# A change to a kernel

A Trainium2 kernel in raw Bass for eight cores. Each change is traced through the code before it is run; then its result is given, and at the end why.

## The inputs

The reference program's inputs, by name, type and shape, before any split over the cores:

~~~text
L0_attn_x: float32 [8, 2048, 2048]
L0_attn_w_project: float32 [6144, 2048]
L0_attn_w_out: float32 [2048, 2048]
L0_ffn_base_w: float32 [2048, 2048]
L0_ffn_base_b: float32 [2048]
L0_ffn_router_w: float32 [8, 2048]
L0_ffn_router_b: float32 [8]
L0_ffn_lora_A: float32 [8, 2048, 16]
L0_ffn_lora_B: float32 [8, 16, 2048]
L1_attn_rms_w: float32 [2048]
L1_attn_A_w: float32 [2048, 2048]
L1_attn_A_b: float32 [2048]
L1_attn_B_w: float32 [2048, 2048]
L1_attn_Ca_w: float32 [2048, 2048]
L1_attn_Cb_w: float32 [2048, 2048]
L1_attn_D_w: float32 [2048, 2048]
L1_attn_out_w: float32 [2048, 2048]
L1_attn_out_b: float32 [2048]
L1_ffn_gate_up_packed: int32 [11264, 256]
L1_ffn_gate_up_scales: float16 [16, 11264]
L1_ffn_down_packed: int32 [2048, 704]
L1_ffn_down_scales: float16 [44, 2048]
~~~

## The kernel

This version passes the check below. Parts that the changes do not touch are left out, as marked.

~~~python
import numpy as np
import ml_dtypes
import concourse.bass as bass
import concourse.mybir as mybir
from concourse.bass_utils import run_bass_kernel_spmd
F32 = mybir.dt.float32
BF16 = mybir.dt.bfloat16
F16 = mybir.dt.float16
I16 = mybir.dt.int16
U16 = mybir.dt.uint16
U32 = mybir.dt.uint32
AL = mybir.AluOpType
# ... lines 13 to 15 left out
D = 2048
T = 2048
TH = 1024
NCH = 16
NH = 16
# ... lines 21 to 23 left out
IH = 5632
GUO = 11264
NGC = 44
# ... lines 27 to 74 left out
class KB:
    def __init__(self, nc):
# ... lines 77 to 82 left out
        base = (nc.sbuf_base + 31) // 32 * 32
# ... lines 84 to 86 left out
    def sem(self, name):
        if name not in self.sems:
            g = self.nc.semaphore(name)
            h = g.__enter__()
            self._semctx.append(g)
            self.sems[name] = h
            self.cnt[name] = 0
        return self.sems[name]
    def inc(self, instr, name, k=1):
        instr.then_inc(self.sem(name), k)
        self.cnt[name] += k
        if k >= 16 and k % 16 == 0:
            self.dma_sems.add(name)
        return self.cnt[name]
    def n(self, name):
        self.sem(name)
        return self.cnt[name]
    def w(self, eng, name, val):
        if val > 0:
            eng.wait_ge(self.sem(name), val)
    def dinc(self, instr, name, idx, k=16):
        self.inc(instr, f"{name}_{idx % 2}", k)
    def dw(self, eng, name, idx, k=16):
        eng.wait_ge(self.sem(f"{name}_{idx % 2}"), k * (idx // 2 + 1))
    def dwfull(self, eng, name, total0, total1):
        self.w(eng, f"{name}_0", total0)
        self.w(eng, f"{name}_1", total1)
    def vop(self, instr, name="vch"):
        return self.inc(instr, name, 1)
    def vwait(self, eng, name="vch"):
        self.w(eng, name, self.n(name))
    def sb(self, name, shape, dt):
        nb = 1
        for s in shape[1:]:
            nb *= s
        nb *= _DTSIZE[dt]
        nb = (nb + 31) // 32 * 32
        for idx, (lo, hi) in enumerate(self.freelist):
            if hi - lo >= nb:
                self.freelist[idx] = (lo + nb, hi)
                if lo + nb == hi:
                    self.freelist.pop(idx)
                self.live[name] = (lo, lo + nb)
                used = sum(b - a for (a, b) in (v for v in self.live.values()))
                self.hwm = max(self.hwm, used)
                return self.nc.alloc_sbuf_tensor_at(name, shape, dt, offset=lo)
        raise MemoryError(f"arena OOM for {name} need {nb} free={self.freelist}")
# ... lines 134 to 145 left out
    def ps(self, name, shape, dt=F32):
        g = self.nc.psum_tensor(name, shape, dt)
# ... lines 148 to 153 stand in the diff
        self.units = [("gu", wb, sl) for wb in range(4) for sl in range(22)] + \
                     [("dn", wb, sl) for wb in range(11) for sl in range(4)]
        self.nu = len(self.units)
        self.ld_i = self.vec_i = self.st_i = 0
        self.ins = ins
        self.scr = scr
# ... lines 160 to 164 left out
    def _src(self, u):
        kind, wb, sl = u
        if kind == "gu":
            return (self.ins["gu16"][wb, :, sl * 512:(sl + 1) * 512],
                    self.ins["gusc"][wb, :, sl * 512:(sl + 1) * 512])
        return (self.ins["dn16"][wb, :, sl * 512:(sl + 1) * 512],
                self.ins["dnsc"][wb, :, sl * 512:(sl + 1) * 512])
    def pump_sync(self, eng, n, lag=2):
        kb = self.kb
        for _ in range(n):
            progressed = False
            while self.st_i < self.nu and (self.st_i <= self.ld_i - lag or self.ld_i >= self.nu):
                self._store(eng)
                progressed = True
            if self.ld_i < self.nu:
                i = self.ld_i
                kb.w(eng, "dq_v", (i - 1) * 2)
                pk_src, sc_src = self._src(self.units[i])
                kb.dinc(eng.dma_start(out=self.pk[i % 2][:], in_=pk_src), "dq_ld", i)
                kb.dinc(eng.dma_start(out=self.sc[i % 2][:], in_=sc_src), "dq_ld", i)
                self.ld_i += 1
                progressed = True
            if not progressed:
# ... lines 188 to 206 stand in the diff
        for _ in range(n):
            if self.vec_i >= self.nu:
                return
            i = self.vec_i
            kb.dw(v, "dq_ld", i, 32)
            words = self.pk[i % 2][:].bitcast(U32)
            S = self.sc[i % 2]
            for p in range(2):
                kb.w(v, "dq_v", 2 * i + p)
                for q in range(2):
                    jp = 2 * p + q
                    if jp < 3:
                        kb.vop(v.tensor_scalar(self.mag[q][:], words, 9 - 4 * jp, 0x0E000E00,
                                               AL.logical_shift_left, AL.bitwise_and))
                        kb.vop(v.tensor_scalar(self.sgn[q][:], words, 12 - 4 * jp, 0x80008000,
                                               AL.logical_shift_left, AL.bitwise_and))
                    else:
                        kb.vop(v.tensor_scalar(self.mag[q][:], words, 3, 0x0E000E00,
                                               AL.logical_shift_right, AL.bitwise_and))
                        kb.vop(v.tensor_single_scalar(self.sgn[q][:], words, 0x80008000, AL.bitwise_and))
                base = kb.n("vch") - 4
                for q in range(2):
# ... lines 229 to 235 stand in the diff
                    w = v.tensor_tensor(ob, self.mag[q][:].bitcast(F16), S[:], AL.mult)
                    if q == 0:
# ... lines 238 to 255 left out
ATT_NEXP = [1 if all(qs == 0 for (_, qs, _) in rec) else len(rec) for (_, rec) in ATT_GROUPS]
ATT_CUMEXP = np.cumsum(ATT_NEXP).tolist()
ATT_QLAST = {}
for _gi, (_qq, _) in enumerate(ATT_GROUPS):
# ... lines 260 to 267 stand in the diff
    total = 12 * 16 + 4
    first_of_block = [gi for gi in range(ATT_NG) if gi == 0 or ATT_GROUPS[gi - 1][0] != ATT_GROUPS[gi][0]]
# ... lines 270 to 272 left out
    for k, gi in enumerate(rest):
        out[gi] = left * (k + 1) // len(rest) - left * k // len(rest)
    steps = []
    for n, (kind, b) in enumerate(ITEMS):
# ... lines 277 to 282 left out
    for gi in range(ATT_NG):
# ... lines 284 to 292 left out
    for n, (kind, b) in enumerate(ROUTER):
# ... lines 294 to 306 left out
def build_program(upto=99):
    nc = bass.Bass("TRN2", target_bir_lowering=False)
    ins = {}
    ins["xT"] = nc.dram_tensor("xT", [D, T], F32, kind="ExternalInput").ap()
    ins["xtok"] = nc.dram_tensor("xtok", [T, D], F32, kind="ExternalInput").ap()
    ins["wqkv"] = nc.dram_tensor("wqkv", [NH, NCH, 128, 384], F32, kind="ExternalInput").ap()
    for nm in ["woT", "baseT", "OwT", "AwT", "BwT", "CawT", "CbwT", "DwT"]:
        ins[nm] = nc.dram_tensor(nm, [NCH, 128, NCH * 128], F32, kind="ExternalInput").ap()
    for nm, shape in [("base_b", [128, NCH]), ("A_b", [128, NCH]), ("out_b", [128, NCH]),
                      ("rms_w", [128, NCH]), ("routerT", [128, NCH * EE]),
                      ("router_b", [EE, 1]), ("aallT", [128, NCH * ER]), ("ballT", [ER, D])]:
        ins[nm] = nc.dram_tensor(nm, shape, F32, kind="ExternalInput").ap()
    ins["gu16"] = nc.dram_tensor("gu16", [4, 128, GUO], I16, kind="ExternalInput").ap()
    ins["gusc"] = nc.dram_tensor("gusc", [4, 128, GUO], F16, kind="ExternalInput").ap()
    ins["dn16"] = nc.dram_tensor("dn16", [11, 128, D], I16, kind="ExternalInput").ap()
    ins["dnsc"] = nc.dram_tensor("dnsc", [11, 128, D], F16, kind="ExternalInput").ap()
    out = nc.dram_tensor("x2T", [D, T], F32, kind="ExternalOutput").ap()
    scr = {
# ... lines 325 to 332 stand in the diff
    negtri_np = np.where(np.arange(128)[:, None] <= np.arange(128)[None, :], 0.0, -1e9).astype(BF).view(np.uint16)
    emap_np = np.zeros((EE, ER), BF)
# ... lines 335 to 340 left out
    kb = KB(nc)
    sb, free = kb.sb, kb.free
# ... lines 343 to 350 left out
    CN2K = sb("CN2K", [128, 1], F32)
    BBH = sb("BBH", [128, NCH], F32)
    OBH = sb("OBH", [128, NCH], F32)
    ABH = sb("ABH", [128, NCH], F32)
# ... lines 355 to 361 left out
    dq = DQ(kb, ins, scr)
    blockg = nc.Block()
    block = blockg.__enter__()
    @block.gpsimd
    def _(g):
        for tile, val in [(ONESF, 1.0), (ONESB, 1.0), (CEXPS, RSQ_HD),
                          (CEXPB, EXP_BIAS), (CN2K, 1.0 / D)]:
            kb.inc(g.memset(tile[:], val), "inim", 1)
        for dst, src in [(BBH[:], ins["base_b"]), (OBH[:], ins["out_b"]),
                         (ABH[:], ins["A_b"]), (RWH[:], ins["rms_w"]),
                         (RBH[:], ins["router_b"]), (BAL[:], ins["ballT"]),
                         (AAL[:], ins["aallT"]), (RTW[:], ins["routerT"])]:
            kb.inc(g.dma_start(out=dst, in_=src), "ini", 16)
        kb.inc(g.dma_start(out=IDENT[:].bitcast(U16), in_=c_ident.ap()), "ini", 16)
        kb.inc(g.dma_start(out=IDENTF[:], in_=c_identf.ap()), "ini", 16)
        kb.inc(g.dma_start(out=NEGT[:].bitcast(U16), in_=c_neg.ap()), "ini", 16)
        kb.inc(g.dma_start(out=EMAP[:].bitcast(U16), in_=c_emap.ap()), "ini", 16)
    INI = kb.n("ini")
    INIM = kb.n("inim")
    QT = [sb(f"QT{i}", [128, T], BF16) for i in range(2)]
    KT = [sb(f"KT{i}", [128, T], BF16) for i in range(2)]
    VTF = [sb(f"VTF{i}", [128, T], BF16) for i in range(2)]
    VX = [sb(f"VX{i}", [128, 512], BF16) for i in range(2)]
# ... lines 385 to 390 left out
    p_hi = kb.ps("p_hi", [128, 2048], F32)
    p_m1 = p_hi[:, 0:512]
    p_m2 = p_hi[:, 512:1024]
    p_tr = p_hi[:, 1024:1536].bitcast(BF16)
    p_st = p_hi[:, 1536:2048]
# ... lines 396 to 399 left out
    def xt_bank(tt, half):
        k = (tt % 2) * 2 + half
# ... lines 402 to 444 stand in the diff
        t.wait_ge(kb.sem("ini"), INI)
        t.wait_ge(kb.sem("inim"), INIM)
        for tt in range(NCH + 4):
            if tt < NCH:
                t.wait_ge(kb.sem("xnk"), tt + 1)
                for half in range(2):
                    kb.w(t, "xte", 2 * (tt - 2) + half + 1)
                    for j in range(8):
                        c = half * 8 + j
                        i = t.transpose(xt_bank(tt, half)[:, j * 128:(j + 1) * 128],
# ... lines 455 to 464 stand in the diff
            for half in range(2):
                s.wait_ge(kb.sem("xth"), 2 * tt + half + 1)
                kb.inc(s.activation(xn_block(tt, half),
                                    xt_bank(tt, half).rearrange("p (c t) -> p c t", t=128), AF.Copy), "xte", 1)
        for tt in range(NCH):
            s.wait_ge(kb.sem("rcv"), tt + 1)
            kb.inc(s.activation(RST[tt % 2][:, 0:1], RST[tt % 2][:, 1:2], AF.Sqrt), "rst", 1)
# ... lines 472 to 481 stand in the diff
            kb.w(sync, "xnk", tt - 2)
            kb.inc(sync.dma_start(out=XTK[tt % 3][:], in_=ins["xtok"][tt * 128:(tt + 1) * 128, :]),
                   f"xtl_{tt % 3}", 16)
        dq.pump_sync(sync, 2, lag=99)
        dq.pump_sync(sync, 4)
    @block.vector
    def _(v):
        def stats(tt):
# ... lines 490 to 497 left out
            kb.vop(v.tensor_scalar(RST[tt % 2][:, 0:1], STM[tt % 2][:, 1:2], 1e-5, None, AL.add, AL.bypass))
            kb.vwait(v)
            kb.inc(v.reciprocal(RST[tt % 2][:, 1:2], RST[tt % 2][:, 0:1]), "rcv", 1)
        def normalise(tt):
            v.wait_ge(kb.sem("rst"), tt + 1)
            kb.w(v, "xth", 2 * (tt - 1))
            kb.inc(v.tensor_scalar(XNK[tt % 2][:], XTK[tt % 3][:], STM[tt % 2][:, 0:1], RST[tt % 2][:, 0:1],
                                   AL.subtract, AL.mult), "xnk", 1)
        for tt in range(NCH):
            stats(tt)
# ... lines 508 to 514 stand in the diff
        EB = [sb(f"EB{i}", [128, 1024], BF16) for i in range(2)]
        RD = sb("RD", [128, 512], F32)
        free("QT0", "KT0", "VTF0", "VX0", "VX1", "WQH0", "WQH1")
# ... lines 518 to 528 left out
        def per_token(col):
# ... lines 530 to 536 left out
        def router_step(t, n, c):
            kind, b = ROUTER[n]
            if c <= 0:
                if n < 2:
                    t.wait_ge(kb.sem("qe"), 16 * NH)
# ... lines 542 to 583 left out
        def top2_gates(v):
# ... lines 585 to 591 left out
            kb.vop(v.scalar_tensor_tensor(LGT[:], LGT[:], -1e9, LGD[:], AL.mult, AL.add))
# ... lines 593 to 595 left out
            kb.vop(v.tensor_tensor(by_token(LGT), by_token(LGD), per_token(m2), AL.is_ge))
            kb.vwait(v)
            v.wait_ge(kb.sem("gex"), 1)
            kb.vop(v.tensor_tensor(LGT[:], LGT[:], EL8[:], AL.mult))
# ... lines 600 to 603 left out
            kb.vwait(v)
            kb.inc(v.tensor_tensor(by_token(G2D), by_token(LGT), per_token(inv), AL.mult), "gts", 1)
        @block.gpsimd
# ... lines 607 to 613 stand in the diff
                    kb.dinc(g.dma_start(out=dst, in_=src), "wq", h, 16)
        @block.tensor
        def _(t):
# ... lines 617 to 623 stand in the diff
                def s_group(gi):
                    qq, rec = ATT_GROUPS[gi]
                    if gi >= 2:
                        t.wait_ge(kb.sem("exf"), base_exp + ATT_CUMEXP[gi - 2])
                    elif h > 0:
                        t.wait_ge(kb.sem("exf"), base_exp)
                    half = (gi % 2) * 1024
                    for kti, (kt, qs, dg) in enumerate(rec):
                        lo = half + kti * 512 + qs
                        i = t.matmul(p_big[:, lo: half + (kti + 1) * 512],
                                     KT[h % 2][:, kt * 128:(kt + 1) * 128],
                                     QT[h % 2][:, qq * 512 + qs:(qq + 1) * 512],
                                     start=True, stop=(dg is None))
                        if dg is not None:
                            i = t.matmul(p_big[:, lo:lo + 128], IDENT[:], NEGT[:], start=False, stop=True)
                    kb.inc(i, "sgr", 1)
                def do_group(gi):
# ... lines 641 to 647 stand in the diff
                    for kti, (kt, qs, dg) in enumerate(rec):
                        st = first and kti == 0
# ... lines 650 to 653 left out
                        i = t.matmul(p_m1[:, qs:512], VTF[h % 2][:, kt * 128:(kt + 1) * 128],
                                     EB[gi % 2][:, kti * 512 + qs:(kti + 1) * 512],
                                     start=st, stop=last)
                    kb.inc(i, "oco", 1)
                for gi in range(ATT_NG):
# ... lines 659 to 668 stand in the diff
            for n, c in RFILL[ATT_NG]:
                router_step(t, n, c)
        @block.scalar
        def _(s):
            s.wait_ge(kb.sem("ini"), INI)
            s.wait_ge(kb.sem("inim"), INIM)
            for h in range(NH):
                base_exp = h * ATT_TOTEXP
                base_grp = h * ATT_NG
                for gi, (qq, rec) in enumerate(ATT_GROUPS):
# ... lines 679 to 686 left out
                    else:
                        for kti, (kt, qs, dg) in enumerate(rec):
                            i = s.activation(EB[gi % 2][:, kti * 512 + qs:(kti + 1) * 512],
# ... lines 690 to 700 stand in the diff
        def _(v):
            for h in range(NH):
# ... lines 703 to 705 left out
                for gi in range(ATT_NG + 1):
                    if gi in BLOCK_END:
# ... lines 708 to 712 left out
                        i = v.scalar_tensor_tensor(OA[:, h * T + qq * 512:h * T + (qq + 1) * 512],
                                                   p_m1, 1.0, RD[:], AL.mult, AL.mult)
# ... lines 715 to 723 left out
        def _(sync):
            dq.pump_sync(sync, 58)
    if upto >= 2:
# ... lines 727 to 747 left out
        def _(g):
            for oc in range(NCH):
                if oc < 2:
                    g.wait_ge(kb.sem("qp"), 16 * NH)
                else:
                    kb.w(g, "ept", 2 * (oc - 1))
                kb.inc(g.dma_start(out=WPA[oc % 2][:], in_=ins["baseT"][oc]), f"wp2_{oc % 2}", 16)
                kb.inc(g.dma_start(out=WPB[oc % 2][:], in_=ins["woT"][oc]), f"wp2_{oc % 2}", 16)
        @block.tensor
        def _(t):
            t.wait_ge(kb.sem("exf"), NH * ATT_TOTEXP)
            for oc in range(NCH):
                kb.dw(t, "wp2", oc, 32)
                for th in range(2):
# ... lines 762 to 771 left out
                    if oc == 0:
                        t.wait_ge(kb.sem("oan"), 4 * (NH - 1) + 2 * th + 2)
# ... lines 774 to 791 left out
        def _(sync):
            for hc in range(32):
                if hc < 2:
                    sync.wait_ge(kb.sem("oco"), NH * ATT_NG)
                    sync.wait_ge(kb.sem("oan"), 4 * NH)
                    sync.wait_ge(kb.sem("rev"), len(ROUTER))
                else:
                    kb.w(sync, "epv", hc - 1)
                kb.dinc(sync.dma_start(out=XB[hc % 2][:], in_=xsrc(hc)), "xl2", hc)
                if hc % 4 != 2:
                    dq.pump_sync(sync, 1)
# ... lines 803 to 807 left out
        def _(s):
            def mean(th):
                s.wait_ge(kb.sem("c3t"), 2 * th + 1)
                s.wait_ge(kb.sem("epv"), 31 + th)
                kb.inc(s.activation(MU[th][:], sum_banks(th, 0), AF.Identity, scale=CN2K[:, 0:1]), "c3s", 1)
            for hc in range(32):
                if hc == 31:
                    mean(0)
                    s.wait_ge(kb.sem("c3v"), 1)
                    kb.inc(s.activation(S1A[0][:], S1A[0][:], AF.Sqrt), "c3s", 1)
                s.wait_ge(kb.sem("epv"), hc + 1)
                kb.w(s, "f3", 2 * hc)
                kb.inc(s.activation(SQT[:], X1B[hc % 2][:], AF.Square), "sq3", 1)
                kb.dinc(s.dma_start(out=x1src(hc), in_=X1B[hc % 2][:]), "x1s", hc)
            mean(1)
            s.wait_ge(kb.sem("c3v"), 2)
            kb.inc(s.activation(S1A[1][:], S1A[1][:], AF.Sqrt), "c3s", 1)
# ... lines 825 to 836 left out
        def _(v):
# ... lines 838 to 861 left out
    if upto >= 3:
# ... lines 863 to 866 left out
        AA = sb("AA", [128, T], F32)
        UU = sb("UU", [128, T], F32)
        YT = [sb(f"YT{c}", [128, T], BF16) for c in range(8)]
# ... lines 870 to 882 left out
        def _(v):
            v.wait_ge(kb.sem("ept"), 32)
            for k in range(NCH):
                z_step(v, k)
            variance(v, 1)
        @block.sync
        def _(sync):
            sync.wait_ge(kb.sem("ept"), 32)
            sync.wait_ge(kb.sem("epv"), 32)
            sync.wait_ge(kb.sem("f3"), 64)
            kb.dwfull(sync, "x1s", 256, 256)
            for k in range(32):
                kb.w(sync, "p3z", k - NXL + 1)
                kb.inc(sync.dma_start(out=X1R[k % NXL][:], in_=x1src(2 * (k % NCH) + k // NCH)),
                       f"xl3_{k % NXL}", 16)
            dq.pump_sync(sync, 24)
    if upto >= 4:
        free("TRZ0", "TRZ1", "S1A0", "S1A1", *[f"X1R{i}" for i in range(3, NXL)])
        YT += [sb(f"YT{c}", [128, T], BF16) for c in range(8, NCH)]
        WKEYS = ["CawT", "CbwT", "AwT", "DwT", "BwT"]
# ... lines 903 to 921 left out
        def _(g):
            g.wait_ge(kb.sem("ept"), 32)
            g.wait_ge(kb.sem("epv"), 32)
            g.wait_ge(kb.sem("f3"), 64)
            kb.dwfull(g, "x1s", 256, 256)
            for r in range(6 * NCH):
                src = ins[WKEYS[r % 5]][r // 5] if r < 5 * NCH else ins["OwT"][r - 5 * NCH]
                if r >= NRING:
                    p = r - NRING
                    g.wait_ge(kb.sem("p4t"), (FIDX[(p // 5, p % 5, 1)] if p < 5 * NCH else 2 * p + 1) + 1)
                kb.inc(g.dma_start(out=WR[r % NRING][:], in_=src), f"wr_{r % NRING}", 16)
        @block.tensor
        def _(t):
            for f, (nn, w, th) in enumerate(FILLS):
                r = 5 * nn + w
                t.wait_ge(kb.sem(f"wr_{r % NRING}"), 16 * (r // NRING + 1))
                wait_slot(t, f)
                dst = fill_slot(f)
                for c in range(NCH):
                    if nn == 0 and w == 0:
                        t.wait_ge(kb.sem("p3z"), NCH * th + c + 1)
                    for s2 in range(2):
                        i = t.matmul(dst[:, s2 * 512:(s2 + 1) * 512],
                                     WR[r % NRING][:, c * 128:(c + 1) * 128],
                                     Z[:, c * T + th * TH + s2 * 512:c * T + th * TH + (s2 + 1) * 512],
                                     start=(c == 0), stop=(c == NCH - 1))
                kb.inc(i, "p4t", 1)
        @block.scalar
        def _(s):
            for nn, w, th in FILLS:
# ... lines 952 to 955 left out
                dst, func, kw = YT[nn], AF.Silu, {}
                if w == 2:
                    dst, func, kw = AA, AF.Sigmoid, {"bias": ABH[:, nn:nn + 1]}
                    kb.w(s, "scn", 2 * (nn - 1) + th + 1)
                elif w == 3:
                    dst, func = UU, AF.Sigmoid
# ... lines 962 to 964 left out
                if (nn, w, th) == (2, 3, 1):
                    for q in range(4):
                        part = S2A[q // 2][:, (q % 2) * 512:(q % 2 + 1) * 512]
# ... lines 968 to 970 left out
        def _(v):
# ... lines 972 to 977 left out
            def scan(nn, th):
                fl, sl = (nn, 4, th), hs(th)
# ... lines 980 to 993 left out
            def recip_rstd(v, th):
                kb.vop(v.tensor_scalar(S2A[th][:], S2A[th][:], 1e-5, None, AL.add, AL.bypass))
                kb.vwait(v)
                for q in range(2):
                    part = S2A[th][:, q * 512:(q + 1) * 512]
# ... lines 999 to 1007 left out
            for nn in range(1, NCH):
                gate(nn, 0)
                gate(nn, 1)
                dq.vec(v, 2)
# ... lines 1012 to 1015 left out
                dq.vec(v, 1)
        @block.sync
# ... lines 1018 to 1024 stand in the diff
             "dq_mag0", "dq_mag1", "dq_sgn0", "dq_sgn1")
        WG6 = [sb("WG60", [128, NCH * 256], BF16)]
        WGU6 = [sb("WGU60", [128, NCH * 256], BF16)]
        TR5 = sb("TR5", [128, TH], F32)
# ... lines 1029 to 1040 stand in the diff
            sync.wait_ge(kb.sem("dq_v"), 2 * dq.nu)
            sync.wait_ge(kb.sem("dq_st_0"), DQST)
            sync.wait_ge(kb.sem("dq_st_1"), DQST)
            load_gu(sync, 0)
        @block.tensor
        def _(t):
            for oc in range(NCH):
                r = 5 * NCH + oc
                t.wait_ge(kb.sem(f"wr_{r % NRING}"), 16 * (r // NRING + 1))
                for th in range(2):
                    f = 2 * r + th
                    wait_slot(t, f)
                    dst = fill_slot(f)
                    for c in range(NCH):
                        if oc == 0:
                            t.wait_ge(kb.sem("p4y"), 2 * c + th + 1)
                        for s2 in range(2):
                            i = t.matmul(dst[:, s2 * 512:(s2 + 1) * 512],
                                         WR[r % NRING][:, c * 128:(c + 1) * 128],
                                         YT[c][:, th * TH + s2 * 512:th * TH + (s2 + 1) * 512],
                                         start=(c == 0), stop=(c == NCH - 1))
                    kb.inc(i, "p4t", 1)
        @block.scalar
        def _(s):
            for hc in range(3):
                s.wait_ge(kb.sem("p3z"), 32)
                kb.inc(s.dma_start(out=X1R[hc][:], in_=x1src(hc)), f"xl5_{hc}", 16)
            for hc in range(32):
                c, th = hc // 2, hc % 2
                s.wait_ge(kb.sem("p5v"), hc + 1)
                kb.dinc(s.dma_start(out=scr["p1"].ap()[c * 128:(c + 1) * 128, th * TH:(th + 1) * TH],
                                    in_=P1S[hc % 2][:]), "p1st", hc)
                if hc + 3 < 32:
                    kb.inc(s.dma_start(out=X1R[hc % 3][:], in_=x1src(hc + 3)), f"xl5_{hc % 3}", 16)
        @block.vector
        def _(v):
# ... lines 1077 to 1086 left out
            v.wait_ge(kb.sem("dq_st_0"), DQST)
            v.wait_ge(kb.sem("dq_st_1"), DQST)
            norm(0)
            for hc in range(32):
# ... lines 1091 to 1097 left out
                kb.vop(v.scalar_tensor_tensor(P1S[hc % 2][:], fill_slot(NFILL + hc), OBH[:, oc:oc + 1],
                                              XN0[:, oc * T + th * TH:oc * T + (th + 1) * TH], AL.add, AL.add))
                kb.vwait(v)
                kb.inc(v.tensor_add(P1S[hc % 2][:], P1S[hc % 2][:], X1R[hc % 3][:]), "p5v", 1)
    if upto >= 6:
        free("P1S0", "P1S1", "TR5", "XB0", "XB1", "S2A0", "S2A1", "X1R0", "X1R1", "X1R2",
             *[f"YT{c}" for c in range(NCH)], *[f"WR{i}" for i in range(NRING)])
        WG6.append(sb("WG61", [128, NCH * 256], BF16))
        WGU6.append(sb("WGU61", [128, NCH * 256], BF16))
        XN1R = XN0
        HQ = sb("HQ", [128, NGC * 512], BF16)
        WD6 = [sb(f"WD6{i}", [128, 11 * 512], BF16) for i in range(2)]
        SG6 = [sb(f"SG6{i}", [128, 512], BF16) for i in range(2)]
        YF = sb("YF", [128, NCH * 512], BF16)
        SQ6 = sb("SQ6", [128, 512], F32)
        S2F = sb("S2F", [128, 512], F32)
# ... lines 1114 to 1119 stand in the diff
            sync.wait_ge(kb.sem("p4t"), 2 * 6 * NCH)
            for tq in range(4):
                for g2 in range(22):
                    li = tq * 22 + g2
                    if tq > 0 and 4 <= g2 <= 19:
                        sdc = g2 - 4
                        sli = (tq - 1) * 16 + sdc
                        sync.wait_ge(kb.sem("p6x2"), sli + 1)
                        kb.dinc(sync.dma_start(out=out[sdc * 128:(sdc + 1) * 128, (tq - 1) * 512:tq * 512],
                                               in_=X2B[sdc % 2][:]), "outs", sli)
                    if li >= 1:
                        kb.w(sync, "hqv", (li - 1) * 2)
                        load_gu(sync, li)
# ... lines 1133 to 1143 stand in the diff
            return BANKS[(tq + 1) % 2][og % 2]
        def up_bank(tq, og):
            return BANKS[(tq + 1) % 2][2 + og % 2]
        def down_bank(tq, dg, dc4):
            return BANKS[(tq + dg) % 2][dc4]
        def sum_bank(tq):
            return BANKS[(tq + 1) % 2][0]
        @block.tensor
        def _(t):
            t.wait_ge(kb.sem("p5n"), 32)
            t.wait_ge(kb.sem("p5v"), 2 * NCH - 2)
            for tq in range(4):
# ... lines 1156 to 1162 stand in the diff
                        kb.w(t, "hqv", gi6 - 1)
                        if tq > 0 and og == 0:
                            t.wait_ge(kb.sem("p6sq"), 16 * (tq - 1) + 12)
                        for c in range(NCH):
                            i = t.matmul(gate_bank(tq, og),
                                         WG6[li % 2][:, c * 256 + j * 128:c * 256 + (j + 1) * 128],
                                         XN1R[:, c * T + tb:c * T + tb + 512],
                                         start=(c == 0), stop=(c == NCH - 1))
                        kb.inc(i, "p6g", 1)
                        for c in range(NCH):
                            i = t.matmul(up_bank(tq, og),
                                         WGU6[li % 2][:, c * 256 + j * 128:c * 256 + (j + 1) * 128],
                                         XN1R[:, c * T + tb:c * T + tb + 512],
                                         start=(c == 0), stop=(c == NCH - 1))
                        kb.inc(i, "p6u", 1)
                        if tq > 0 and og == 1:
                            t.wait_ge(kb.sem("p6sf"), 16 * tq)
# ... lines 1180 to 1185 stand in the diff
                        if kq == 0:
                            t.wait_ge(kb.sem("hqv"), 44 * (tq + 1))
                            if di == 0:
                                t.wait_ge(kb.sem("p5v"), 2 * NCH)
                            if dg == 0:
                                kb.w(t, "p6v2", tq)
                            else:
                                kb.w(t, "p6sq", tq * 16 + (dg - 1) * 4)
                        for ch in range(11):
                            for dc4 in range(4):
                                i = t.matmul(down_bank(tq, dg, dc4),
                                             WD6[di % 2][:, ch * 512 + dc4 * 128:ch * 512 + dc4 * 128 + 128],
                                             HQ[:, (kq * 11 + ch) * 512:(kq * 11 + ch + 1) * 512],
                                             start=(kq == 0 and ch == 0), stop=(kq == 3 and ch == 10))
                        kb.inc(i, "p6dk", 1)
# ... lines 1201 to 1203 left out
        def _(s):
# ... lines 1205 to 1207 left out
            for tq in range(4):
                for og in range(44):
                    gi6 = tq * 44 + og
                    if tq > 0 and og % 2 == 0 and 8 <= og <= 38:
                        pli = (tq - 1) * 16 + (og - 4) // 2
                        pdc, ptq = pli % 16, pli // 16
                        kb.w(s, "p6x2", pli - 1)
                        kb.dinc(s.dma_start(out=P1B[pdc % 2][:],
                                            in_=scr["p1"].ap()[pdc * 128:(pdc + 1) * 128,
                                                               ptq * 512:(ptq + 1) * 512]),
                                "p1l6", pli)
                    if tq > 0 and og == 4:
                        s.wait_ge(kb.sem("p6v2"), tq)
                        kb.w(s, "p6x2", 16 * (tq - 1))
                        kb.inc(s.activation(GF[:], S2F[:], AF.Sqrt), "p6s2", 1)
# ... lines 1223 to 1233 stand in the diff
                        kb.inc(i, "p6ys", 1)
                        kb.w(s, "p6sf", fli)
                        i = s.activation(SQ6[:], down_bank(tq, dgi, dc4), AF.Square, scale=WSC)
                        kb.inc(i, "p6sq", 1)
# ... lines 1238 to 1249 stand in the diff
                dc, ltq = li % 16, li // 16
                kb.dw(v, "p1l6", li)
                if li >= 2:
                    kb.dw(v, "outs", li - 2)
                v.wait_ge(kb.sem("p6s2"), ltq + 1)
                kb.vwait(v)
                kb.vop(v.scalar_tensor_tensor(X2B[dc % 2][:], YF[:, dc * 512:(dc + 1) * 512], 1.0,
                                              GF[:], AL.mult, AL.mult))
                kb.vwait(v)
                i = v.tensor_add(X2B[dc % 2][:], X2B[dc % 2][:], P1B[dc % 2][:])
                kb.inc(i, "p6x2", 1)
            def rms(tq):
                v.wait_ge(kb.sem("p6st"), tq + 1)
                kb.vwait(v)
                kb.vop(v.tensor_scalar(S2F[:], sum_bank(tq), 1.0 / D, 1e-6, AL.mult, AL.add))
                kb.vwait(v)
                kb.inc(v.reciprocal(S2F[:], S2F[:]), "p6v2", 1)
            for tq in range(4):
                for og in range(44):
                    gi6 = tq * 44 + og
                    if og == 0 and tq > 0:
                        v.wait_ge(kb.sem("p6dk"), 16 * tq)
                    v.wait_ge(kb.sem("p6gs"), gi6 + 1)
                    v.wait_ge(kb.sem("p6u"), gi6 + 1)
                    i = v.scalar_tensor_tensor(HQ[:, og * 512:(og + 1) * 512],
                                               up_bank(tq, og), WSC, SG6[og % 2][:], AL.mult, AL.mult)
# ... lines 1276 to 1278 left out
                    if tq > 0 and og % 2 == 1 and 5 <= og < 37:
                        x2_chunk((tq - 1) * 16 + (og - 5) // 2)
                for fi16 in range(16):
                    v.wait_ge(kb.sem("p6sq"), tq * 16 + fi16 + 1)
                    if fi16 == 0:
                        kb.w(v, "p6s2", tq)
                        i = v.tensor_copy(S2F[:], SQ6[:])
                    else:
# ... lines 1287 to 1302 stand in the diff
            sync.wait_ge(kb.sem(nm), kb.cnt[nm])
    blockg.__exit__(None, None, None)
# ... lines 1305 to 1328 left out
~~~

## The check

Each version is built for the chip and then run in the instruction-level simulator with its race detector on. The run must end, and the outputs must be finite and agree with the reference within bounds. A version can fail by a data race, a semaphore race, a deadlock, NaN or inf, wrong values, a read of memory that it has not written, or a refusal by the build. The simulator fills memory that was never written with NaN and refuses most reads of bytes that still belong to an earlier tile.

## Change 1, to the kernel above

~~~diff
--- before.py
+++ after.py
@@ -148,6 +148,8 @@
         t = g.__enter__()
         self.guards[name] = g
         return t
+GROW = NCH * 256
+DROW = 11 * 512
 class DQ:
     def __init__(self, kb, ins, scr):
         self.kb = kb
@@ -188,19 +190,26 @@
                 break
         while lag < 99 and self.st_i < self.ld_i - 1:
             self._store(eng)
+    @staticmethod
+    def stored(i):
+        return 16 * i + 16 * min(i, 88)
     def _store(self, eng):
         kb = self.kb
         i = self.st_i
         kind, wb, sl = self.units[i]
         scrt = self.scr["wgu"] if kind == "gu" else self.scr["wdn"]
-        ncols = GUO if kind == "gu" else D
-        R = 4 if kind == "gu" else 11
         for p in range(2):
-            off = wb * 128 * ncols + sl * 512 + 2 * p * R * 128 * ncols
-            dst = bass.AP(scrt, off, [[ncols, 128], [R * 128 * ncols, 2], [1, 512]])
+            src = self.out[p][:].rearrange("p (j o) -> p j o", j=2)
+            if kind == "gu":
+                dsts = [(bass.AP(scrt, (2 * sl + k) * 128 * GROW + (2 * p * 4 + wb) * 256,
+                                 [[GROW, 128], [4 * 256, 2], [1, 256]]),
+                         src[:, :, k * 256:(k + 1) * 256]) for k in range(2)]
+            else:
+                dsts = [(bass.AP(scrt, (sl * 4 + 2 * p) * 128 * DROW + wb * 512,
+                                 [[DROW, 128], [128 * DROW, 2], [1, 512]]), src)]
             eng.wait_ge(kb.sem("dq_v"), 2 * i + p + 1)
-            kb.inc(eng.dma_start(out=dst, in_=self.out[p][:].rearrange("p (j o) -> p j o", j=2)),
-                   f"dq_st_{p}", 16)
+            for dst, part in dsts:
+                kb.inc(eng.dma_start(out=dst, in_=part), f"dq_st_{p}", 16)
         self.st_i += 1
     def vec(self, v, n):
         kb = self.kb
@@ -229,7 +238,7 @@
                     kb.w(v, "vch", base + 2 * q + 2)
                     kb.vop(v.tensor_tensor(self.mag[q][:], self.mag[q][:], self.sgn[q][:], AL.bitwise_or))
                 if i > 0:
-                    v.wait_ge(kb.sem(f"dq_st_{p}"), 16 * i)
+                    v.wait_ge(kb.sem(f"dq_st_{p}"), self.stored(i))
                 for q in range(2):
                     kb.w(v, "vch", base + 5 + q)
                     ob = self.out[p][:, q * 512:(q + 1) * 512]
@@ -260,8 +269,9 @@
     ATT_QLAST[_qq] = _gi
 ATT_TOTEXP = ATT_CUMEXP[-1]
 BLOCK_END = {gi + 1: qq for qq, gi in ATT_QLAST.items()}
-DQ_ATT = [(1, 1, 2, 0)] * 15 + [(0, 0, 0, 0)]
-ITEMS_FIRST = [(k, b) for b in range(4) for k in "QKVT"]
+DQ_ATT = [(0, 1, 1, 0)] + [(1, 1, 2, 0)] * 14 + [(0, 0, 0, 0)]
+EARLY = [(hh, k, b) for b in range(4)
+         for hh, k in [(0, "Q"), (0, "V"), (0, "K"), (0, "T"), (1, "V"), (1, "Q"), (1, "K"), (1, "T")]]
 ITEMS = [("Q", 0), ("Q", 1), ("Q", 2), ("Q", 3), ("K", 0), ("K", 1), ("K", 2), ("K", 3),
          ("V", 0), ("V", 1), ("T", 0), ("V", 2), ("T", 1), ("V", 3), ("T", 2), ("T", 3)]
 def _fill():
@@ -325,8 +335,8 @@
         "x1": nc.dram_tensor("s_x1", [D, T], F32, kind="Internal"),
         "xn1": nc.dram_tensor("s_xn1", [D, T], BF16, kind="Internal"),
         "p1": nc.dram_tensor("s_p1", [D, T], F32, kind="Internal"),
-        "wgu": nc.dram_tensor("s_wgu", [D, GUO], BF16, kind="Internal"),
-        "wdn": nc.dram_tensor("s_wdn", [IH, D], BF16, kind="Internal"),
+        "wgu": nc.dram_tensor("s_wgu", [44, 128, GROW], BF16, kind="Internal"),
+        "wdn": nc.dram_tensor("s_wdn", [16, 128, DROW], BF16, kind="Internal"),
     }
     ident_np = np.eye(128, dtype=BF).view(np.uint16)
     identf_np = np.eye(128, dtype=np.float32)
@@ -402,43 +412,46 @@
         return p_xt[:, k * 1024:(k + 1) * 1024]
     def xn_block(tt, half):
         return XN0[:].rearrange("p (c t) -> p c t", t=T)[:, half * 8:(half + 1) * 8, tt * 128:(tt + 1) * 128]
-    def item_of(hh, n):
-        return (ITEMS if hh else ITEMS_FIRST)[n]
-    def item_f32(hh, n):
-        return p_st[:, 0:512] if n % 2 == 0 else p_hi[:, 1024:1536]
-    def item_bf16(hh, n):
-        return p_st[:, 0:256].bitcast(BF16) if n % 2 == 0 else p_tr[:, 0:512]
-    def item_step(t, hh, n, c):
-        kind, b = item_of(hh, n)
-        m = hh * 16 + n
+    def item(m):
+        return EARLY[m] if m < 32 else (m // 16, *ITEMS[m % 16])
+    def item_f32(m):
+        return p_st[:, 0:512] if m % 2 == 0 else p_hi[:, 1024:1536]
+    def item_bf16(m):
+        return p_st[:, 0:256].bitcast(BF16) if m % 2 == 0 else p_tr[:, 0:512]
+    def last_use_of_weights(hh):
+        return max(m for m in range(16 * max(hh, 0) if hh > 1 else 0, 16 * hh + 16 if hh > 1 else 32)
+                   if item(m)[0] == hh and item(m)[1] != "T") + 1
+    def item_step(t, m, c):
+        hh, kind, b = item(m)
         if c <= 0:
-            if n == 0:
+            if kind != "T":
                 kb.dw(t, "wq", hh, 32)
             kb.w(t, "qe", m - 1)
         if kind == "T":
-            nv = (ITEMS if hh else ITEMS_FIRST).index(("V", b))
-            t.wait_ge(kb.sem("qe"), hh * 16 + nv + 1)
+            base = 0 if m < 32 else 16 * hh
+            nv = next(k for k in range(base, m) if item(k) == (hh, "V", b))
+            t.wait_ge(kb.sem("qe"), nv + 1)
             for j in range(4):
-                i = t.transpose(item_bf16(hh, n)[:, j * 128:(j + 1) * 128],
+                i = t.transpose(item_bf16(m)[:, j * 128:(j + 1) * 128],
                                 VX[b % 2][:, j * 128:(j + 1) * 128], IDENT[:])
             kb.inc(i, "qp", 1)
         else:
             pi = "QKV".index(kind)
-            i = t.matmul(item_f32(hh, n),
+            i = t.matmul(item_f32(m),
                          WQH[hh % 2][:, c * 384 + pi * 128:c * 384 + pi * 128 + 128],
                          XN0[:, c * T + b * 512:c * T + (b + 1) * 512],
                          start=(c == 0), stop=(c == NCH - 1))
             if c == NCH - 1:
                 kb.inc(i, "qp", 1)
-    def item_evac(s, hh, n):
-        kind, b = item_of(hh, n)
-        s.wait_ge(kb.sem("qp"), hh * 16 + n + 1)
+    def item_evac(s, m):
+        hh, kind, b = item(m)
+        s.wait_ge(kb.sem("qp"), m + 1)
         if kind == "V":
-            dst, src = VX[b % 2][:], item_f32(hh, n)
+            dst, src = VX[b % 2][:], item_f32(m)
         elif kind == "T":
-            dst, src = VTF[hh % 2][:, b * 512:(b + 1) * 512], item_bf16(hh, n)
+            dst, src = VTF[hh % 2][:, b * 512:(b + 1) * 512], item_bf16(m)
         else:
-            dst, src = (QT if kind == "Q" else KT)[hh % 2][:, b * 512:(b + 1) * 512], item_f32(hh, n)
+            dst, src = (QT if kind == "Q" else KT)[hh % 2][:, b * 512:(b + 1) * 512], item_f32(m)
         kb.inc(s.activation(dst, src, AF.Copy), "qe", 1)
     @block.tensor
     def _(t):
@@ -455,10 +468,10 @@
                                         XNK[tt % 2][:, c * 128:(c + 1) * 128], IDENT[:])
                     kb.inc(i, "xth", 1)
             if tt >= 4:
-                n = tt - 4
-                t.wait_ge(kb.sem("xte"), 8 * (n // 4 + 1))
-                for c in range(NCH) if n % 4 < 3 else [-1]:
-                    item_step(t, 0, n, c)
+                for m in (2 * tt - 8, 2 * tt - 7):
+                    t.wait_ge(kb.sem("xte"), 8 * (m // 8 + 1))
+                    for c in range(NCH) if item(m)[1] != "T" else [-1]:
+                        item_step(t, m, c)
     @block.scalar
     def _(s):
         def evac(tt):
@@ -472,10 +485,11 @@
             if tt > 0:
                 evac(tt - 1)
                 if tt >= 5:
-                    item_evac(s, 0, tt - 5)
+                    item_evac(s, 2 * tt - 10)
+                    item_evac(s, 2 * tt - 9)
         evac(NCH - 1)
-        for n in range(NCH - 5, 16):
-            item_evac(s, 0, n)
+        for m in range(2 * NCH - 10, 32):
+            item_evac(s, m)
     @block.sync
     def _(sync):
         for tt in range(NCH):
@@ -508,7 +522,7 @@
             if tt > 0:
                 normalise(tt - 1)
         normalise(NCH - 1)
-        dq.vec(v, 4)
+        dq.vec(v, 6)
     free(*[f"XTK{i}" for i in range(3)], *[f"{n}{i}" for n in ("XNK", "STB", "STM", "RST") for i in range(2)])
     if upto >= 1:
         OA = sb("OA", [128, NH * T], BF16)
@@ -607,7 +621,7 @@
         def _(g):
             for h in range(NH):
                 if h >= 2:
-                    g.wait_ge(kb.sem("qp"), 16 * (h - 2) + 15)
+                    g.wait_ge(kb.sem("qp"), last_use_of_weights(h - 2))
                 for half in range(2):
                     src = ins["wqkv"][h, half * 8:(half + 1) * 8, :, :].transpose([1, 0, 2])
                     dst = WQH[h % 2][:].rearrange("p (c o) -> p c o", o=384)[:, half * 8:(half + 1) * 8]
@@ -617,7 +631,7 @@
             t.wait_ge(kb.sem("ini"), INI)
             t.wait_ge(kb.sem("inim"), INIM)
             for h in range(NH):
-                t.wait_ge(kb.sem("qe"), 16 * h + (8 if h else 16))
+                t.wait_ge(kb.sem("qe"), 32 if h < 2 else 16 * h + 8)
                 base_exp = h * ATT_TOTEXP
                 base_grp = h * ATT_NG
                 base_oan = h * 4
@@ -641,7 +655,7 @@
                     qq, rec = ATT_GROUPS[gi]
                     t.wait_ge(kb.sem("exf"), base_exp + ATT_CUMEXP[gi])
                     if gi == 0:
-                        t.wait_ge(kb.sem("qe"), 16 * (h + 1))
+                        t.wait_ge(kb.sem("qe"), max(32, 16 * (h + 1)))
                     first = (gi == 0 or ATT_GROUPS[gi - 1][0] != qq)
                     if first:
                         kb.w(t, "oan", base_oan + qq)
@@ -659,10 +673,10 @@
                     s_group(gi)
                     if gi >= 1:
                         do_group(gi - 1)
-                    if h + 1 < NH:
+                    if 1 <= h < NH - 1:
                         for n, c in FILL[gi]:
-                            item_step(t, h + 1, n, c)
-                    else:
+                            item_step(t, 16 * (h + 1) + n, c)
+                    elif h == NH - 1:
                         for n, c in RFILL[gi]:
                             router_step(t, n, c)
                 do_group(ATT_NG - 1)
@@ -690,11 +704,11 @@
                                              p_big[:, half + kti * 512 + qs:half + (kti + 1) * 512],
                                              AF.Exp, bias=CEXPB[:, 0:1], scale=CEXPS[:, 0:1])
                             kb.inc(i, "exf", 1)
-                    if h + 1 < NH:
+                    if 1 <= h < NH - 1:
                         for n, c in FILL[gi]:
                             if c in (-1, NCH - 1):
-                                item_evac(s, h + 1, n)
-                    elif gi == 7:
+                                item_evac(s, 16 * (h + 1) + n)
+                    elif h == NH - 1 and gi == 7:
                         s.wait_ge(kb.sem("gsh"), 1)
                         kb.inc(s.activation(EL8[:], EL8[:], AF.Exp), "gex", 1)
         @block.vector
@@ -1018,7 +1032,7 @@
         def _(sync):
             dq.pump_sync(sync, 30)
     if upto >= 5:
-        DQST = dq.nu * 16
+        DQST = dq.stored(dq.nu)
         assert dq.st_i == dq.vec_i == dq.ld_i == dq.nu
         free("AA", "UU",
              "dq_pk0", "dq_pk1", "dq_sc0", "dq_sc1", "dq_out0", "dq_out1",
@@ -1029,12 +1043,8 @@
         P1S = [sb(f"P1S{i}", [128, TH], F32) for i in range(2)]
         def load_gu(eng, li):
             g2 = li % 22
-            for dst, col in [(WG6, g2 * 256), (WGU6, IH + g2 * 256)]:
-                for hf in range(2):
-                    kb.inc(eng.dma_start(
-                        out=dst[li % 2][:].rearrange("p (c o) -> p c o", o=256)[:, hf * 8:(hf + 1) * 8],
-                        in_=scr["wgu"].ap().rearrange("(c p) o -> p c o", p=128)[
-                            :, hf * 8:(hf + 1) * 8, col:col + 256]), f"wg6_{li % 2}", 16)
+            for dst, tile in [(WG6, g2), (WGU6, 22 + g2)]:
+                kb.inc(eng.dma_start(out=dst[li % 2][:], in_=scr["wgu"].ap()[tile]), f"wg6_{li % 2}", 16)
         @block.sync
         def _(sync):
             sync.wait_ge(kb.sem("p4y"), 2 * NCH)
@@ -1114,6 +1124,13 @@
         GF = sb("GF", [128, 512], F32)
         P1B = [sb(f"P1B{i}", [128, 512], F32) for i in range(2)]
         X2B = [sb(f"X2B{i}", [128, 512], F32) for i in range(2)]
+        XN1F = XN1R[:].bitcast(F32)
+        P1L = [XN1F[:, dc * 512:(dc + 1) * 512] for dc in range(NCH)]
+        WDX = [XN1R[:, 16384 + k * 5632:16384 + (k + 1) * 5632] for k in range(2)]
+        X2L = [buf[:].bitcast(F32)[:, k * 512:(k + 1) * 512] for buf in (*WG6, *WGU6) for k in range(4)]
+        DONE = sb("DONE", [128, 1], F32)
+        def down_tile(di):
+            return WDX[di - 62] if di >= 62 else WD6[di % 2][:]
         @block.sync
         def _(sync):
             kb.dwfull(sync, "p1st", 256, 256)
@@ -1133,11 +1150,12 @@
                 for dg in range(4):
                     for kq in range(4):
                         di = tq * 16 + dg * 4 + kq
-                        kb.w(sync, "p6dk", di - 1)
-                        kb.inc(sync.dma_start(
-                            out=WD6[di % 2][:].rearrange("p (c o) -> p c o", o=512),
-                            in_=scr["wdn"].ap().rearrange("(c p) o -> p c o", p=128)[
-                                :, kq * 11:(kq + 1) * 11, dg * 512:(dg + 1) * 512]), f"wd6_{di % 2}", 16)
+                        if di >= 62:
+                            sync.wait_ge(kb.sem("p6u"), 4 * NGC)
+                        else:
+                            kb.w(sync, "p6dk", di - 1)
+                        kb.inc(sync.dma_start(out=down_tile(di), in_=scr["wdn"].ap()[dg * 4 + kq]),
+                               f"wd6_{di % 2}", 16)
         BANKS = [[p_hi[:, k * 512:(k + 1) * 512] for k in range(4)],
                  [p_big[:, k * 512:(k + 1) * 512] for k in range(4)]]
         def gate_bank(tq, og):
@@ -1156,7 +1174,7 @@
                 tb = tq * 512
                 for g2 in range(22):
                     li = tq * 22 + g2
-                    kb.dw(t, "wg6", li, 64)
+                    kb.dw(t, "wg6", li, 32)
                     for j in range(2):
                         gi6 = li * 2 + j
                         og = g2 * 2 + j
@@ -1180,6 +1198,20 @@
                             kb.inc(t.matmul(sum_bank(tq - 1), ONESF[:], S2F[:], start=True, stop=True),
                                    "p6st", 1)
                 for dg in range(4):
+                    if tq == 3 and dg == 3:
+                        t.wait_ge(kb.sem("p6sq"), tq * 16 + 8)
+                        for dc4 in range(4):
+                            for kq in range(4):
+                                di = 60 + kq
+                                if dc4 == 0:
+                                    kb.dw(t, "wd6", di, 16)
+                                for ch in range(11):
+                                    i = t.matmul(down_bank(tq, dg, dc4),
+                                                 down_tile(di)[:, ch * 512 + dc4 * 128:ch * 512 + dc4 * 128 + 128],
+                                                 HQ[:, (kq * 11 + ch) * 512:(kq * 11 + ch + 1) * 512],
+                                                 start=(kq == 0 and ch == 0), stop=(kq == 3 and ch == 10))
+                            kb.inc(i, "p6dk", 1)
+                        continue
                     for kq in range(4):
                         di = tq * 16 + dg * 4 + kq
                         kb.dw(t, "wd6", di, 16)
@@ -1223,11 +1255,20 @@
                     s.wait_ge(kb.sem("p6g"), gi6 + 1)
                     kb.w(s, "hqv", gi6 - 1)
                     kb.inc(s.activation(SG6[og % 2][:], gate_bank(tq, og), AF.Silu, scale=WSC), "p6gs", 1)
+                if tq == 3:
+                    s.wait_ge(kb.sem("p6u"), 4 * NGC)
+                    for dc in range(NCH):
+                        kb.inc(s.dma_start(out=P1L[dc], in_=scr["p1"].ap()[dc * 128:(dc + 1) * 128, 3 * 512:4 * 512]),
+                               "p1ll", 16)
+                    s.activation(DONE[:], CN2K[:], AF.Sqrt)
                 for dgi in range(4):
-                    s.wait_ge(kb.sem("p6dk"), tq * 16 + (dgi + 1) * 4)
+                    if tq < 3 or dgi < 3:
+                        s.wait_ge(kb.sem("p6dk"), tq * 16 + (dgi + 1) * 4)
                     if dgi == 0:
                         kb.w(s, "p6x2", 16 * tq)
                     for dc4 in range(4):
+                        if tq == 3 and dgi == 3:
+                            s.wait_ge(kb.sem("p6dk"), 60 + dc4 + 1)
                         fli = tq * 16 + dgi * 4 + dc4
                         i = s.activation(YF[:, (dgi * 4 + dc4) * 512:(dgi * 4 + dc4 + 1) * 512],
                                          down_bank(tq, dgi, dc4), AF.Copy, scale=WSC)
@@ -1238,12 +1279,12 @@
             s.wait_ge(kb.sem("p6v2"), 4)
             kb.w(s, "p6x2", 48)
             kb.inc(s.activation(GF[:], S2F[:], AF.Sqrt), "p6s2", 1)
-            for li in range(3 * 16 + 2, 64):
-                dc = li % 16
-                kb.w(s, "p6x2", li - 1)
-                kb.dinc(s.dma_start(out=P1B[dc % 2][:],
-                                    in_=scr["p1"].ap()[dc * 128:(dc + 1) * 128, 3 * 512:4 * 512]),
-                        "p1l6", li)
+        X2_POOL = [2, 5, 8, 11, 14]
+        X2_DVE = [dc for dc in range(NCH) if dc not in X2_POOL]
+        def last_chunk(eng, dc, name):
+            kb.inc(eng.tensor_tensor(X2L[dc], YF[:, dc * 512:(dc + 1) * 512], GF[:], AL.mult), name, 1)
+            eng.wait_ge(kb.sem(name), kb.n(name))
+            kb.inc(eng.tensor_tensor(X2L[dc], X2L[dc], P1L[dc], AL.add), name, 1)
         @block.vector
         def _(v):
             def x2_chunk(li):
@@ -1287,16 +1328,26 @@
                         i = v.tensor_add(S2F[:], S2F[:], SQ6[:])
                     kb.inc(i, "p6sf", 1)
             rms(3)
-            for li in range(3 * 16, 64):
-                x2_chunk(li)
+            v.wait_ge(kb.sem("p1ll"), 16 * NCH)
+            v.wait_ge(kb.sem("p6u"), 4 * NGC)
+            v.wait_ge(kb.sem("p6s2"), 4)
+            for dc in X2_DVE:
+                last_chunk(v, dc, "x2v")
+        @block.gpsimd
+        def _(g):
+            g.wait_ge(kb.sem("p1ll"), 16 * NCH)
+            g.wait_ge(kb.sem("p6ys"), 64)
+            g.wait_ge(kb.sem("p6s2"), 4)
+            for dc in X2_POOL:
+                last_chunk(g, dc, "x2g")
         @block.sync
         def _(sync):
             for dc in range(NCH):
-                li = 3 * 16 + dc
-                sync.wait_ge(kb.sem("p6x2"), li + 1)
-                kb.dinc(sync.dma_start(out=out[dc * 128:(dc + 1) * 128, 3 * 512:4 * 512],
-                                       in_=X2B[dc % 2][:]), "outs", li)
-            kb.dwfull(sync, "outs", 16 * 32, 16 * 32)
+                name, order = ("x2g", X2_POOL) if dc in X2_POOL else ("x2v", X2_DVE)
+                sync.wait_ge(kb.sem(name), 2 * order.index(dc) + 2)
+                kb.inc(sync.dma_start(out=out[dc * 128:(dc + 1) * 128, 3 * 512:4 * 512], in_=X2L[dc]), "outl", 16)
+            sync.wait_ge(kb.sem("outl"), 16 * NCH)
+            kb.dwfull(sync, "outs", 16 * 24, 16 * 24)
     @block.sync
     def _(sync):
         for nm in sorted(kb.dma_sems):
~~~

### Trace

1. Inventory, in diff order.
   - `GROW`, `DROW`: row lengths 4096 and 5632.
   - `stored` and `_store`: `dq_st_p` counts and scratch layout. A "gu" unit now makes two DMAs per p.
   - `vec`: the `dq_st` wait.
   - `DQ_ATT`, `EARLY`, `vec(v, 6)`: heads 0 and 1 are both projected up front.
   - `wgu`, `wdn`: tiled shapes.
   - `item`, `item_step`, `item_evac`: one index m over `qe`, `qp`, `wq`, banks `p_st` and `p_tr`, and `VX`.
   - Phase-0 tensor and scalar loops: two items per tt.
   - Weight loads: gate `last_use_of_weights`.
   - Attention: `qe` thresholds, and filling only in heads 1 to 14.
   - `DQST`, `load_gu`: contiguous loads, 32 per li.
   - Phase 6: views `P1L`, `WDX` in XN1R and `X2L` in WG6/WGU6; tile `DONE`; loads di 62 and 63; last down group ordered by dc4; `p1ll`; final chunks split over vector and gpsimd with `x2v`, `x2g`, `outl`.

2. Scratch layout. Formerly row chunk (2p+j)*4+wb. Now the column offset is `(2 * p * 4 + wb) * 256` plus j*1024, which is the same chunk times 256. Tile 2*sl+k holds columns from sl*512+k*256, so gate is tile g2 and up is 22+g2, as `load_gu` reads. The largest column is 11*256+1024+255 = 4095, inside the row. For "dn" the tile is sl*4+2p+j = dg*4+kq and the offset is wb*512, which is ch*512. The layouts agree.

3. Store counts. `stored(1)` = 32, `stored(88)` = 2816, `stored(132)` = 2112+1408 = 3520; by addition 88*32+44*16 = 3520. Could two in-flight units meet one wait? Unit i's store follows `dq_v` 2i+p+1, and that follows the wait for `stored(i)`. Both DMAs of one unit are covered by the full total, so this closes.

4. Unit balance. Vector: 6+2+56 = 64, where before it was 4+60. Sync: 2+4+58 = 64. After six loads, `self.st_i < self.ld_i - 1` leaves five stored, and vec of unit 5 needs `stored(5)`. No cycle.

5. Early items. Trips tt=4 (m 0, 1), tt=12 (m 16, 17), tt=19 (m 30, 31). Banks go by parity, and `kb.w(t, "qe", m - 1)` frees item m-2's bank. At m=3, T needs `qe` 2; scalar trip 5 evacuates m 0 and 1 after `evac(4)`, which needs only the transposes of tensor trip 4. Does V of head 1 (m=4) overwrite VX while T of head 0 reads it? Its evacuation waits `qp` 5, which counts item 3's transposes. Scalar's tail, range(22, 32), continues from 2*15-9 = 21. Every item is evacuated once.

6. Weights. `last_use_of_weights(0)` = 27 (K, b=3, m=26), for head 1 it is 31 (m=30), and for head 2 it is 46 (m=45). Later heads take m from 32 to 255, so the `qp` and `qe` totals stay at 256. Head 2's items overwrite QT0, KT0 and VTF0 during head 1. Their evacuations wait on `qp` from matmuls issued after all of head 0's, and the Trainium skill states that matmuls complete in program order. Closed.

7. `load_gu` makes two DMAs of 16 per li, so `kb.dw(t, "wg6", li, 32)` is the full count. Load li waits `hqv` (li-1)*2, which follows use of li-2, whose wait has therefore passed. One li per parity is in flight.

8. New views. XN1R has 32768 bf16 elements. `P1L` ends at 16384 and `WDX` ends at 16384+11264 = 27648. Both are written after `p6u` 176, the last gate/up read. `X2L` is 4 buffers of 4 chunks; vector waits `p6u`, and gpsimd inherits it through `p1ll`. GF and YF come from `p6s2` 4 and `p6ys` 64. Gpsimd touches only SBUF. `DONE` is 32 bytes and is written but never read.

9. The down loads of tq 3. The lines are
   `if di >= 62: sync.wait_ge(kb.sem("p6u"), 4 * NGC)`
   `else: kb.w(sync, "p6dk", di - 1)`
   with the increment on `f"wd6_{di % 2}"`. By hand: di 58 waits `p6dk` 57, di 59 waits 58, di 60 waits 59, di 61 waits 60. Through di 61 the rule means that when di is issued, group di-2 is consumed, so its wait on the same semaphore has passed. Only one DMA per semaphore is then in flight.

10. For di 62 the `p6dk` wait is gone. `p6u` reached 176 before any down matmul of tq 3, since the tensor queue issues those afterwards, so this wait is already met. Sync therefore issues di 62 directly after di 61, and then di 63. What does sync know of di 60 by then? It saw `p6dk` 60, which counts groups 0 to 59. None of those needs di 60 to have landed.

11. So wd6_0 stands at 30*16 = 480 from di 0 to 58, with di 60 and di 62 both in flight, each worth +16. Tensor's `kb.dw(t, "wd6", di, 16)` for di 60 waits 16*31 = 496. Increments from di 62 can supply part or all of that. The same holds on wd6_1: di 61 and di 63 are both pending against the wait for 496.

12. Does issue order on the sync queue close it? The Trainium skill's DMA page says completion is not FIFO per issuing engine, and that two in-flight DMAs sharing a semaphore can let a wait pass before the earlier one has fully landed; it records stale reads from this. No other wait of tensor covers di 60 before its matmuls: `p6sq` 56 concerns evacuation alone. The buffers themselves differ (WD6[0] against WDX[0]), so it is the semaphore that is ambiguous.

13. Is the same pattern elsewhere in the change? `p1ll` has 16 DMAs on one semaphore but is waited at 256, the total. `outl` is likewise waited in full. `outs` is 24 per parity, since chunks 0 to 47 remain, matching 16*24. `x2v` and `x2g` count on one engine each. Only `wd6` has a partial wait with two DMAs pending.

14. The rest of the last group. Bank set (3+3)%2 = 0 was last used by dg 1, whose squares end at `p6sq` 56, the value waited for. `p6dk` runs 61 to 64 per dc4, and scalar waits `60 + dc4 + 1`. Scalar still loads p1 chunks 48 and 49 into P1B unused; the waits on `p6x2` 47 and 48 are met by 48 chunks. No deadlock.

15. Weighing. Layouts, counts, banks and views close. What remains is steps 9 to 12: both parities of `wd6` have two unordered loads pending against a wait for the first. The ambiguity is in the program on any schedule, though stale data need not appear. The forecast is a semaphore race, with some doubt over whether same-queue increments are taken as ordered.

Verdict before the run: it fails with a semaphore race (chance of passing: 14 in 100).

### Result

The version failed with a semaphore race.

~~~text
SemaphoreRace: SP (I-26212) increments semaphore 172:wd6_0 from 496 to 512 and is not ordered after PE (I-34852)'s wait for it >= 496, which can be met by SP (I-26208) (incremented it to 496) and also by this update: on hardware the wait may pass after either.
~~~

## Trying a fix

Steps 9 to 12 already found this fault. The PE wait for 496 on `wd6_0` is the one for di 60; I-26208 is likely its load and I-26212 that of di 62, which raises the count to 512. On `wd6_1`, di 61 and di 63 have the same fault.

~~~diff
--- before.py
+++ after.py
@@ -1156,5 +1156,5 @@
                             kb.w(sync, "p6dk", di - 1)
                         kb.inc(sync.dma_start(out=down_tile(di), in_=scr["wdn"].ap()[dg * 4 + kq]),
-                               f"wd6_{di % 2}", 16)
+                               f"wdx_{di - 62}" if di >= 62 else f"wd6_{di % 2}", 16)
         BANKS = [[p_hi[:, k * 512:(k + 1) * 512] for k in range(4)],
                  [p_big[:, k * 512:(k + 1) * 512] for k in range(4)]]
@@ -1205,5 +1205,8 @@
                                 di = 60 + kq
                                 if dc4 == 0:
-                                    kb.dw(t, "wd6", di, 16)
+                                    if di >= 62:
+                                        kb.dw(t, "wdx", di - 62, 16)
+                                    else:
+                                        kb.dw(t, "wd6", di, 16)
                                 for ch in range(11):
                                     i = t.matmul(down_bank(tq, dg, dc4),
~~~

Loads 62 and 63 now count on `wdx_0` and `wdx_1`, each waited for at its full 16. `wd6_0` and `wd6_1` end at 496 with one load pending at a time, and the early prefetch stays. Two more semaphores are taken, and the closing loop drains them through `dma_sems`. What remains is a fault in the new final chunks or views that the first report hid; their waits check out on the printed lines. Chance of passing: 84 in 100.

The patched version passed the check.

The run confirms that giving tiles 62 and 63 the semaphores `wdx_0` and `wdx_1` removes the report, and the check finds no second fault behind it; the patched version was not run on a chip. The patch cures the fault and adds no wait to the issue of either load; it takes two more semaphores. Both parities were mended in one patch, so neither half is tested alone.

## Why change 1 failed

An increment that a wait for at least a count did not count, but that could help to meet it in place of one that it counted, is safe only when it is ordered after that wait or after the increments that the wait counted. Issue on one queue gives neither. In the passing kernel `kb.w(sync, "p6dk", di - 1)` gave the first: tile di-2 was already consumed, so its wait had passed.

The matmuls that use tile 60 could read stale bytes on a chip. The Trainium skill's DMA page reports stale reads on trn2 when two in-flight DMAs share a semaphore. No run on a chip tested this kernel for them.

The trace in hindsight. The forecast was right, and by the true cause. Steps 9 to 12 decided it, and they hold: step 10 saw that the `p6u` wait is already met, step 11 counted the semaphore, and step 12 rested on the DMA page's completion rule. The message names `wd6_0` only; that `wd6_1` has the same fault, as step 11 says, follows from the code, and the patch moves the late load of each parity. The result settles the doubt of step 15: the increments of two loads are not taken as ordered merely because the loads share a queue. The patched version's pass supports steps 2 to 8, 13 and 14 for the simulator.

To carry over. When a change drops the wait that kept a DMA behind the consumer of an earlier load, check whether both loads still increment one semaphore: a wait for the first count can then be met by the second, unless the second load's increment is ordered after that wait or after the first load's completion.
